# A change to a kernel

A Trainium2 kernel in raw Bass. Each change is traced through the code before it is run; then its result is given, and at the end why.

## The inputs

From the reference program:

~~~python
kernel_name = 'mk_seq_postln_d1_jaxref_r8_e687d2'
_drawn_inputs = setup_inputs
def setup_inputs(seed: int=0):
    np.random.seed(seed)
    _w = jnp.asarray
    def _L0_attn_setup():
        import jax, jax.numpy as jnp
        import numpy as np
        DIM = 128
        HEADS = 16
        HEAD_DIM = DIM // HEADS
        FEAT = 32
        B, N = (4, 512)
        def _elu1(x):
            return jnp.where(x > 0, x + 1.0, jnp.exp(x))
        key = jax.random.key(seed)
        k_x, k_qkv, k_proj, k_wo, k_bo = jax.random.split(key, 5)
        x = jax.random.normal(k_x, (B, N, DIM), dtype=jnp.float32)
        w_qkv = jax.random.normal(k_qkv, (DIM, 3 * DIM), dtype=jnp.float32) * (1.0 / np.sqrt(DIM))
        proj_matrix = jax.random.normal(k_proj, (HEADS, HEAD_DIM, FEAT), dtype=jnp.float32) * (1.0 / np.sqrt(HEAD_DIM))
        w_out = jax.random.normal(k_wo, (DIM, DIM), dtype=jnp.float32) * (1.0 / np.sqrt(DIM))
        b_out = jax.random.normal(k_bo, (DIM,), dtype=jnp.float32) * 0.01
        return {'x': x, 'w_qkv': w_qkv, 'proj_matrix': proj_matrix, 'w_out': w_out, 'b_out': b_out}
    _L0_attn_in = _L0_attn_setup()
    def _L0_ffn_setup():
        import jax, jax.numpy as jnp
        import numpy as np
        B, S, H, F, E = (4, 256, 128, 512, 8)
        key = jax.random.key(seed)
        ks = jax.random.split(key, 8)
        s = 1.0 / np.sqrt(H)
        sf = 1.0 / np.sqrt(F)
        return {'x': jax.random.normal(ks[0], (B, S, H), jnp.float32), 'wr': jax.random.uniform(ks[1], (H, E), jnp.float32, -s, s), 'br': jax.random.uniform(ks[2], (E,), jnp.float32, -s, s), 'w1': jax.random.uniform(ks[3], (E, H, F), jnp.float32, -s, s), 'b1': jax.random.uniform(ks[4], (E, F), jnp.float32, -s, s), 'w2': jax.random.uniform(ks[5], (E, F, H), jnp.float32, -sf, sf), 'b2': jax.random.uniform(ks[6], (E, H), jnp.float32, -sf, sf)}
    _L0_ffn_in = _L0_ffn_setup()
    _d = {'L0_attn_x': _L0_attn_in['x'], 'L0_attn_w_qkv': _L0_attn_in['w_qkv'], 'L0_attn_proj_matrix': _L0_attn_in['proj_matrix'], 'L0_attn_w_out': _L0_attn_in['w_out'], 'L0_attn_b_out': _L0_attn_in['b_out'], 'L0_ffn_wr': _L0_ffn_in['wr'], 'L0_ffn_br': _L0_ffn_in['br'], 'L0_ffn_w1': _L0_ffn_in['w1'], 'L0_ffn_b1': _L0_ffn_in['b1'], 'L0_ffn_w2': _L0_ffn_in['w2'], 'L0_ffn_b2': _L0_ffn_in['b2']}
    _x0 = _d['L0_attn_x']
    _d['L0_attn_x'] = jax.random.normal(jax.random.fold_in(jax.random.key(seed), 1), (4, 1024, 128), dtype=_x0.dtype)
    del _x0
    return _d
def setup_inputs(seed=0):
    import zlib
    import numpy as np
    out = dict(_drawn_inputs(seed))
    spreads = {}
    factors = {'L0_ffn_b1': 3.144}
    for name, (base, spread) in spreads.items():
        noise = np.random.default_rng([zlib.crc32(name.encode()), seed]).standard_normal(out[name].shape)
        drawn = base * np.exp(spread * noise) if base else spread * noise
        out[name] = jnp.asarray(drawn.astype(out[name].dtype))
    for name, factor in factors.items():
        out[name] = (out[name] * factor).astype(out[name].dtype)
    return out
~~~

## The kernel

This version passes the check below. Parts that the changes do not touch are left out, as marked.

~~~python
from contextlib import ExitStack
import concourse.bass as bass
from concourse import mybir
F32 = mybir.dt.float32
F32R = mybir.dt.float32r
BF16 = mybir.dt.bfloat16
I32 = mybir.dt.int32
ALU = mybir.AluOpType
ACT = mybir.ActivationFunctionType
AX = mybir.AxisListType
ENG = mybir.EngineType
P = 128
LN_EPS = 1e-5
DEN_EPS = 1e-8
def build(nc, x, w_qkv, proj, w_out, b_out, wr, br, w1, b1, w2, b2, out):
    B, N, D = x.shape
    H, HD, F = proj.shape
    E, _, FF = w1.shape
    T = B * N // P
    TB = N // P
    GT = 4
    G = T // GT
    NF = H * F
    C = NF // P
    HC = H // C
    CD = HC * HD
    FC = FF // P
# ... lines 28 to 31 left out
    assert D == P and C * P == NF and GT * P == 512 and FF == 512 and E == 8
# ... lines 33 to 37 left out
    with ctx:
        def sb(name, shape, dt=F32):
            return ctx.enter_context(nc.sbuf_tensor(name, shape, dt))
        def sem(name):
            return ctx.enter_context(nc.semaphore(name))
        pair = [ctx.enter_context(nc.psum_tensor(f"pair{i}", [P, 1024], F32)) for i in range(3)]
        bank = [pair[i // 2][:, (i % 2) * 512:(i % 2 + 1) * 512] for i in range(6)]
        bank += [ctx.enter_context(nc.psum_tensor(f"bank{i}", [P, 512], F32)) for i in range(6, 8)]
        ident = sb("ident", [P, P])
        before = sb("before", [P, P], BF16)
        ones_bf = sb("ones_bf", [P, P], BF16)
        head_mask = sb("head_mask", [P, H])
        wqkv_sb = sb("wqkv_sb", [P, 3 * D])
        proj_sb = sb("proj_sb", [P, F])
        proj_diag = sb("proj_diag", [P, H, F])
        wT = sb("wT", [P, 2, P])
        wq_part = sb("wq_part", [P, 2, NF], F32R)
        wkv_part = sb("wkv_part", [P, 2, NF + D + E], F32R)
        mean_of = sb("mean_of", [P, P])
# ... lines 57 to 68 left out
        wr_sb = sb("wr_sb", [P, E])
        br_sb = sb("br_sb", [P, E])
        WB = 6
        w1_slot = sb("w1_slot", [P, WB, FF])
        WX = FF + D + FC
        w2_sb = sb("w2_sb", [P, E * WX])
        w2_parts = w2_sb[:, :].rearrange("p (e x) -> p e x", e=E)
        b1_rows = sb("b1_rows", [E * FC, P])
# ... lines 77 to 79 left out
        x_all = sb("x_all", [P, T, D])
        xT_all = sb("xT_all", [P, 2, T * P], F32R)
        KB = 4
        kfeat = sb("kfeat", [P, KB, NF])
        VB = 2 * GT
        ksum = sb("ksum", [P, 2, NF])
# ... lines 86 to 144 left out
        xs_more = x_all[:, :, :].rearrange("p t d -> p (t d)")[:, 0:(NT - XS) * RW].rearrange("p (t w) -> p t w", w=RW)
# ... lines 146 to 156 left out
        proj_in = sem("proj_in")
        wr_in = sem("wr_in")
# ... lines 159 to 162 left out
        b1_turned = sem("b1_turned")
        b1_ready = sem("b1_ready")
# ... lines 165 to 174 left out
        w_feat_pre = sem("w_feat_pre")
        w_high = sem("w_high")
        w_low = sem("w_low")
        wr_mean = sem("wr_mean")
# ... lines 179 to 187 left out
        x_turned = sem("x_turned")
        xT_high = sem("xT_high")
        xT_low = sem("xT_low")
# ... lines 191 to 255 left out
        def reach(eng, s, count):
            if not isinstance(count, int) or count > 0:
                eng.wait_ge(s, count)
# ... lines 259 to 267 left out
        def product(out, weights, moving, spans, start=True):
            for w, m in ((0, 0), (0, 1), (1, 0)):
                for to, of in spans:
                    last = nc.tensor.matmul(out[:, to], weights[:, w, :], moving[:, m, of], start=(start and w + m == 0), stop=(w == 1))
            return last
        HALF = NF // 2
        UT, UB = T // 2, TB // 2
        def pair_sums(u):
            return u - (u + 1) // UB if u > 0 else 0
        def summed(u):
            return u % UB < UB - 1
        kv_spans = [(slice(0, HALF), slice(0, HALF)), (slice(512, 512 + HALF + D + E), slice(HALF, NF + D + E))]
        keys = [pair[i][:, :].rearrange("p (a f) -> p a f", a=2)[:, :, 0:HALF] for i in range(3)]
        values = [pair[i][:, 512 + HALF:512 + HALF + D + E] for i in range(3)]
        kvT_part = [pair[i][:, HALF:512] for i in range(3)]
        kv_bank, xT_bank = bank[6], bank[7]
        def kvT_pair(b):
            return ((b + 1) * TB + 4) % 3 if b < B - 1 else 2
        kexp = qexp
        hT = qfeat[:, 0, 2:4, :]
        q_bank = [bank[7], bank[0], bank[1], bank[2]]
        num_bank, den_bank = bank[3], bank[6]
        o_tiles = pair[2][:, :].rearrange("p (a f) -> p a f", a=2)[:, :, 0:2 * (D + E)].rearrange("p a (i f) -> p a i f", i=2)
        def rank_slots(g):
            return bank[5 if g < G - 3 else 7][:, 384:384 + (GT + 1) * E]
        xs_bank, h_bank, y_bank = bank[0], [bank[1], bank[2]], [bank[3], bank[6], bank[4], bank[5]]
        GA, GB = 4, 6
        NA, NB = [-((E * (P - 1) - g * GT * P) // P) for g in (GA, GB)]
        assert NA < XS < NB < NT and (NT - XS) * RW <= T * D and (NB - XS) * RW <= 2 * GT * D
        BATCHES = [range(i, i + 4) for i in range(0, 20, 4)] + [range(i, i + 3) for i in range(20, 29, 3)] + [range(29, 31), range(31, 33), range(33, 36)]
        ALONE = BATCHES[-1][-1] + 1
        assert ALONE == NT - 3
        LAST_OF = {tiles[-1]: j for j, tiles in enumerate(BATCHES)}
        NORMALISED_IN = {8: 0, 10: 1, 13: 2, 16: 3, 20: 4, 23: 5, 26: 6, 29: 7, 31: 8, 33: 9}
        STORED_FIRST = (2, 3, 3, 3, 3, 3, 3, 2, 1, 2, 3)
        def row_slot(t):
            return xs[:, t, :] if t < XS else xs_more[:, t - XS, :]
        block = ctx.enter_context(nc.Block())
        @block.sync
        def _(sp):
# ... lines 308 to 315 stand in the diff
            sp.dma_start(b1_rows[:, :], b1.rearrange("e (c p) -> (e c) p", p=P)).then_inc(b1_in, 16)
            load_x(1)
            sp.dma_start(bout_sb[:, :], b_out.rearrange("(a d) -> a d", a=1).to_broadcast([P, D])).then_inc(const_in, 16)
            sp.dma_start(br_sb[:, :], br.rearrange("(a d) -> a d", a=1).to_broadcast([P, E])).then_inc(const_in, 16)
            for g in range(2, G):
                load_x(g)
            empty_rows = sorted_rows.rearrange("(p n c r) w -> n p c (r w)", n=NPF, c=PC, r=PR)
            def prefill(n):
                sp.dma_start(empty_rows[n], pad_rows[:, :, :].rearrange("p r w -> p (r w)").unsqueeze(1).to_broadcast([P, PC, PR * RW])
                             ).then_inc(prefilled, 16)
            sp.wait_ge(pads_ready, 1)
            for n in range(NPF):
                prefill(n)
            for c in range(FC):
                sp.dma_start(w2_parts[:, :, c * D:(c + 1) * D], w2[:, c * P:(c + 1) * P, :].rearrange("e p h -> p e h")
                             ).then_inc(ffn_in, 16)
            sp.dma_start(w2_parts[:, :, FF:FF + D], b2.unsqueeze(0).to_broadcast([P, E, D])).then_inc(ffn_in, 16)
            w1_pieces = w1.rearrange("e h (c d) -> (e h c) d", d=P)
            def load_rows(t):
                reach(sp, xs_turned, t - XS + 1)
                at = offset(sp, ENG.SP, row_tab, t, E * CAP - P)
                sp.dma_start(row_slot(t), sorted_rows[bass.ds(at, P), :]).then_inc(xs_loaded[t % XS], 16)
            def load_weights(t):
                reach(sp, hid_pre, t - WB + 1)
                at = offset(sp, ENG.SP, e_tab, t, (E - 1) * FF, TAB_E)
                sp.dma_start(w1_slot[:, t % WB, :], w1_pieces[bass.ds(at, FF), :].rearrange("(p c) d -> p (c d)", c=FC)
                             ).then_inc(w1_loaded[t % WB], 16)
            for t in range(4):
                load_weights(t)
            for i in range(XR):
                sp.wait_ge(scattered[i], 16 * GT * len(range(i, GA, XR)))
            for t in range(4):
                load_rows(t)
            for t in range(4, WB):
                load_weights(t)
            for t in range(4, NA):
                load_rows(t)
            for t in range(WB, NA + 2):
                load_weights(t)
            for i in range(XR):
                sp.wait_ge(scattered[i], 16 * GT * len(range(i, GB, XR)))
            sp.wait_ge(res_ready, 2)
# ... lines 358 to 363 left out
            for i in range(XR):
                sp.wait_ge(scattered[i], 16 * GT * G // XR)
            sp.wait_ge(res_ready, G)
# ... lines 367 to 370 left out
            sp.wait_ge(stored, 16 * NT)
        @block.gpsimd
        def _(pool):
# ... lines 374 to 376 left out
            g_.memset(ident[:, :], 1.0).then_inc(zeroed, 1)
            g_.memset(head_mask[:, :], 1.0).then_inc(zeroed, 1)
            g_.memset(mean_of[:, :], 1.0 / D)
# ... lines 380 to 384 left out
            g_.affine_select(out=ident[:, :], in_=ident[:, :], compare_op=ALU.is_equal, fill=0.0, base=0,
                             pattern=[[-1, P]], channel_multiplier=1).then_inc(ident_ready, 1)
            g_.affine_select(out=head_mask[:, :], in_=head_mask[:, :], compare_op=ALU.is_ge, fill=0.0, base=0,
                             pattern=[[-HD, H]], channel_multiplier=1).then_inc(zeroed, 1)
# ... lines 389 to 391 left out
            g_.affine_select(out=head_mask[:, :], in_=head_mask[:, :], compare_op=ALU.is_ge, fill=0.0, base=HD - 1,
                             pattern=[[HD, H]], channel_multiplier=-1).then_inc(mask_ready, 1)
# ... lines 394 to 418 left out
            def residual_base(g):
                tiles = slice(g * GT, (g + 1) * GT)
                pool.wait_ge(x_turned, (g + 1) * GT)
                g_.tensor_tensor(x_all[:, tiles, :], x_all[:, tiles, :],
                                 bout_sb[:, :].unsqueeze(1).to_broadcast([P, GT, D]), ALU.add).then_inc(xb_done, 1)
            def score_base(g):
                tiles = slice(g * GT, (g + 1) * GT)
# ... lines 426 to 428 left out
                g_.tensor_tensor(x_score[:, tiles, :], vals[:, at:at + GT, D:D + E],
                                 bout_score[:, :].unsqueeze(1).to_broadcast([P, GT, E]), ALU.add).then_inc(xw_ready, 1)
            def inverse_deviation(g):
                par = g % 2
                pool.wait_ge(ve_ready, g + 1)
                reach(pool, x1_ready, g - 1)
# ... lines 435 to 443 left out
            def scatter(g, tiles):
# ... lines 445 to 450 left out
                for i in tiles:
# ... lines 452 to 460 left out
            def inverse_deviations(j):
                at = slice(BATCHES[j][0], BATCHES[j][-1] + 1)
# ... lines 463 to 469 left out
            def pair_sum(u):
                n = pair_sums(u)
                pool.wait_ge(k_done, 2 * u + 2)
                reach(pool, ksum_added, n - 1)
                at = 2 * u % KB
                g_.tensor_tensor(ksum[:, n % 2, :], kfeat[:, at, :], kfeat[:, at + 1, :], ALU.add).then_inc(ksum_ready, 1)
            for u in range(UT):
                if summed(u):
                    pair_sum(u)
                if u % 2:
                    score_base(u // 2)
            pool.wait_ge(const_in, 16 * 2)
            for g in range(G):
                residual_base(g)
            for s in range(G):
                group_step(s)
            scatter(G - 4, range(GT))
            token_numbers(G - 2)
            inverse_deviation(G - 2)
            scatter(G - 3, range(0, 2))
            token_numbers(G - 1)
            inverse_deviation(G - 1)
            scatter(G - 3, range(2, GT))
            scatter(G - 2, range(GT))
            scatter(G - 1, range(GT))
            inverse_deviations(0)
            for j, tiles in enumerate(BATCHES):
                half = STORED_FIRST[j]
                for t in tiles[0:half]:
                    store(t)
                if j + 1 < len(BATCHES):
                    inverse_deviations(j + 1)
                for t in tiles[half:]:
                    store(t)
            for t in range(ALONE, NT):
                store(t)
        @block.tensor
        def _(pe):
            mm = nc.tensor.matmul
            def keep_awake(n):
                for _ in range(n):
                    mm(bank[5][:, :], ones_bf[:, :], share[:, :].to_broadcast([P, 512]), start=True, stop=True)
            pe.wait_ge(ones_ready, 1)
            keep_awake(4)
            pe.wait_ge(ident_ready, 1)
# ... lines 515 to 546 stand in the diff
                    heads = slice(k * CD, (k + 1) * CD)
                    last = mm(kv_bank[heads, a * P:(a + 1) * P], weights(heads), feats[:, k * P:(k + 1) * P],
                              start=start, stop=stop, skip_group_check=True)
                return last
            def add_kv(t):
# ... lines 552 to 557 stand in the diff
                    add_to(1, lambda heads: ones_kv[:, :], kfeat[:, t % KB, :], False, False)
                add_to(0, lambda heads: vals[:, t % VB, heads], kfeat[:, t % KB, :], t % TB == 0, t % TB == TB - 1).then_inc(kv_added, 1)
            def add_pair_sum(u):
                n = pair_sums(u)
                pe.wait_ge(ksum_ready, n + 1)
                add_to(1, lambda heads: ones_kv[:, :], ksum[:, n % 2, :], False, False).then_inc(ksum_added, 1)
            def turn_kv(b):
                pe.wait_ge(kvT_kept, b + 1)
                pe.wait_ge(k_done, min((b + 1) * TB + 2, T))
                for a in range(2):
# ... lines 568 to 574 stand in the diff
                nc.tensor.transpose(bank[6][:, 0:E * FC], b1_rows[:, :], ident[0:E * FC, 0:E * FC]).then_inc(b1_turned, 1)
            def score_weights():
                pe.wait_ge(woutT_ready, 1)
                pe.wait_ge(wr_mid_ready, 1)
                mm(bank[4][:, P:P + E], woutT[:, :], wr_mid[:, :], start=True, stop=True)
                mm(bank[4][:, P + E:P + 2 * E], bout_col[:, :].to_broadcast([P, P]), wr_mid[:, :], start=True, stop=True).then_inc(wout_pre, 1)
            def q_chunk(g, k):
                n = g * C + k
                reach(pe, q_done, n - QB + 1)
                if n in (1, 2):
                    pe.wait_ge(k_done, T - 1)
                    pe.wait_ge(v_ready, T - 1)
                mm(q_bank[n % QB][:, :], ones_bf[:, :], share[:, :].to_broadcast([P, 512]), start=True, stop=False)
                product(q_bank[n % QB], wq_part[:, :, k * P:(k + 1) * P], xT_all[:, :, g * 512:(g + 1) * 512],
                        [(slice(0, 512), slice(0, 512))], start=False).then_inc(q_pre, 1)
            turn_group(0)
            other_weights()
            pe.wait_ge(pool_consts, 1)
            for u in range(UT + 3):
                if u == UT + 2:
                    q_chunk(0, 2)
                if u > UB and u % UB == 2:
                    turn_kv(u // UB - 1)
                if 0 <= u < UT:
                    keys_values(2 * u)
# ... lines 600 to 605 stand in the diff
                    if u == UT:
                        q_chunk(0, 0)
                    add_kv(2 * u - 2)
                    if (u - 1) % UB:
                        add_pair_sum(u - 2)
                    if u == UT:
                        q_chunk(0, 1)
                    add_kv(2 * u - 1)
            def attend(g):
                b = g * GT // TB
                pe.wait_ge(q_done, C * (g + 1))
                pe.wait_ge(kv_kept, B)
                reach(pe, attnT_ready, g)
                for a, done in ((1, den_pre), (0, attn_pre)):
                    for k in range(C):
                        heads = slice(k * CD, (k + 1) * CD)
                        at = (b * 2 + a) * D + k * CD
                        last = mm((den_bank, num_bank)[a == 0][heads, :], kv_diag[:, at:at + CD], qfeat[:, g % 2, k, :],
                                  start=True, stop=True, skip_group_check=True)
                    last.then_inc(done, 1)
            def stay_awake(n, out):
                for _ in range(n):
                    mm(out, ones_bf[:, :], share[:, :].to_broadcast([P, 512]), start=True, stop=True)
            def project(g):
                pe.wait_ge(attnT_ready, g + 1)
                reach(pe, res_ready, g)
                reach(pe, mid_ready, g)
                for i in range(GT):
                    last = mm(o_tiles[:, i // 2, i % 2, :], attnT[:, g % 2, i * P:(i + 1) * P], wout_sb[:, :],
                              start=True, stop=True)
                last.then_inc(out_pre, 1)
            def ranks(g):
                pe.wait_ge(onehot_ready, g + 1)
                reach(pe, next_ready, g)
                reach(pe, row_ready, g)
                if g < G - 3:
                    pe.wait_ge(mid_ready, g + 2)
                mm(rank_slots(g), before[:, :], onehot[:, :, :].rearrange("p i e -> p (i e)"), start=True, stop=False)
                for i in range(GT):
                    last = mm(rank_slots(g)[:, (i + 1) * E:(GT + 1) * E], ones_bf[:, :],
# ... lines 646 to 661 left out
            def weights_of(t):
                w_at[t] = offset(pe, ENG.PE, w_tab, t, (E - 1) * WX)
                if t == 0:
                    pe.wait_ge(ffn_in, 16 * (FC + 1))
            def turn(t):
                pe.wait_ge(xs_loaded[t % XS], 16 * (t // XS + 1))
                reach(pe, xsT_ready, t)
                nc.tensor.transpose(xs_bank[:, 0:P], row_slot(t)[:, 0:D], ident[:, :]).then_inc(xs_turned, 1)
            def up(t):
                pe.wait_ge(xsT_ready, t + 1)
                pe.wait_ge(w1_loaded[t % WB], 16 * (t // WB + 1))
                reach(pe, hT_ready, FC * (t - 1))
                for k in range(FC):
                    last = mm(h_bank[t % 2][:, k * P:(k + 1) * P], w1_slot[:, t % WB, k * P:(k + 1) * P], xsT[:, t % 2, :],
                              start=True, stop=True)
                last.then_inc(hid_pre, 1)
            def down(t):
# ... lines 679 to 683 left out
                reach(pe, yx_ready, t - 3)
                for k in range(FC):
                    pe.wait_ge(hT_ready, FC * t + k + 1)
                    last = mm(y_bank[t % 4][:, 0:D], hT[:, t % 2, k * P:(k + 1) * P],
                              w2_sb[:, bass.ds(w_at[t] + k * D, D)], start=(k == 0), stop=(k == FC - 1))
                last.then_inc(y_pre, 1)
            def tile_step(s):
                if s + 2 < NT:
                    turn(s + 2)
                    weights_of(s + 2)
                if s + 1 < NT:
                    up(s + 1)
                down(s)
            for s in range(G):
                group_step(s)
            pe.wait_ge(q_done, C * (G - 1) + 2)
            stay_awake(12, bank[0])
            project(G - 2)
            attend(G - 1)
            ranks(G - 3)
            stay_awake(3, bank[2])
            turn(0)
            weights_of(0)
            stay_awake(6, bank[2])
            up(0)
            turn(1)
            weights_of(1)
            stay_awake(6, bank[2])
            project(G - 1)
            up(1)
            turn(2)
            weights_of(2)
            down(0)
            ranks(G - 2)
            up(2)
            turn(3)
            weights_of(3)
            down(1)
            ranks(G - 1)
            up(3)
            turn(4)
            weights_of(4)
            down(2)
            for s in range(3, NT):
                tile_step(s)
# ... lines 729 to 743 stand in the diff
            def exp_keys(t):
                act.wait_ge(kv_pre, t + 1)
                reach(act, k_done, t - 2)
                e = kexp[:, t % 3, :].rearrange("p (a f) -> p a f", a=2)
                if t % 2:
                    a_.activation(e, keys[t % 3], ACT.Relu, bias=zero[:, :], scale=-1.0).then_inc(k_neg, 1)
                    act.wait_ge(k_neg, t // 2 + 1)
                    a_.activation(kexp[:, t % 3, :], kexp[:, t % 3, :], ACT.Exp, bias=zero[:, :], scale=-1.0).then_inc(k_exp, 1)
                else:
                    a_.activation(e, keys[t % 3], ACT.Exp).then_inc(k_exp, 1)
            def keep_values(t):
                if t >= VB:
                    act.wait_ge(kv_added, t - VB + 1)
                    act.wait_ge(xw_ready, (t - VB) // GT + 1)
                a_.copy(vals[:, t % VB, :], values[t % 3]).then_inc(v_ready, 1)
            def keep_kvT(b):
                act.wait_ge(kv_added, (b + 1) * TB)
                reach(act, kvT_turned, b)
                a_.copy(kvT[:, :], kv_bank[:, 0:2 * P]).then_inc(kvT_kept, 1)
            def exp_q(g, k):
                n = g * C + k
                act.wait_ge(q_pre, n + 1)
                reach(act, q_done, n - QB + 1)
# ... lines 767 to 775 stand in the diff
                if u == UT + 1:
                    exp_q(0, 0)
                    exp_q(0, 1)
                if u > UB and u % UB == 1:
                    keep_kvT(u // UB - 1)
                if 0 <= u < UT:
# ... lines 782 to 787 stand in the diff
                act.wait_ge(den_pre, g + 1)
                reach(act, rden_ready, g - 1)
                a_.activation(den_inv[:, g % 2, :], den_bank[:, :], ACT.Ln, bias=den_eps[:, :]).then_inc(log_ready, 1)
                act.wait_ge(log_ready, g + 1)
                a_.activation(den_inv[:, g % 2, :], den_inv[:, g % 2, :], ACT.Exp, bias=zero[:, :], scale=-1.0).then_inc(inv_ready, 1)
            def layer_norm(g):
                par = g % 2
                act.wait_ge(shift_ready, g + 1)
                act.wait_ge(number_ready, g + 1)
                for i in range(GT):
                    last = a_.activation(x1[:, g % XR, i, 0:D], res[:, par, i, :], ACT.Identity,
                                         bias=shift[:, par, i:i + 1], scale=rstd[:, par, i:i + 1])
                last.then_inc(x1_ready, 1)
            def group_step(s):
                if 0 < s < G:
                    exp_q(s, 0)
                    exp_q(s, 1)
                if s < G:
                    exp_q(s, 2)
                if 0 <= s - 3 < G:
                    layer_norm(s - 3)
                if 0 <= s - 1 < G:
                    inverse(s - 1)
                if s < G:
                    exp_q(s, 3)
            w_at = {}
            def keep_rows(t):
                act.wait_ge(xs_turned, t + 1)
                reach(act, hid_pre, t - 1)
                a_.copy(xsT[:, t % 2, :], xs_bank[:, 0:P]).then_inc(xsT_ready, 1)
                w_at[t] = offset(act, ENG.Activation, w_tab, t, (E - 1) * WX)
            def gelu(t):
                if t == 0:
                    act.wait_ge(b1_ready, 1)
                    act.wait_ge(attn_pre, G)
                reach(act, y_pre, t - 1)
                act.wait_ge(hid_pre, t + 1)
                for k in range(FC):
                    a_.activation(hT[:, t % 2, k * P:(k + 1) * P], h_bank[t % 2][:, k * P:(k + 1) * P], ACT.Gelu,
                                  bias=w2_sb[:, bass.ds(w_at[t] + (FF + D + k), 1)]).then_inc(hT_ready, 1)
            def tile_step(s):
                if s + 2 < NT:
                    keep_rows(s + 2)
                if s + 1 < NT:
                    gelu(s + 1)
            for s in range(G):
                group_step(s)
            layer_norm(G - 3)
            inverse(G - 1)
            keep_rows(0)
            a_.preload_act_table_set("gelu_and_others")
            gelu(0)
            keep_rows(1)
            layer_norm(G - 2)
            gelu(1)
            keep_rows(2)
            gelu(2)
            keep_rows(3)
            layer_norm(G - 1)
            gelu(3)
            keep_rows(4)
            for s in range(3, NT):
                tile_step(s)
            a_.preload_act_table_set("natural_log_exp_and_others")
            def inverse_deviation(n, tiles):
                at = slice(tiles[0] - ALONE, tiles[-1] + 1 - ALONE)
                act.wait_ge(mv3_ready, tiles[-1] + 1)
                a_.activation(log3[:, at], mv3[:, tiles[0]:tiles[-1] + 1, 1], ACT.Ln, bias=ln_eps[:, :]).then_inc(log3_ready, 1)
                act.wait_ge(log3_ready, n + 1)
                a_.activation(inv3[:, at], log3[:, at], ACT.Exp, bias=zero[:, :], scale=-0.5).then_inc(inv3_ready, 1)
            inverse_deviation(0, (NT - 3, NT - 2))
            inverse_deviation(1, (NT - 1,))
        @block.vector
        def _(dve):
            v = nc.vector
            dve.wait_ge(mask_ready, 1)
            dve.wait_ge(proj_in, 16)
            v.tensor_tensor(proj_diag[:, :, :], proj_sb[:, :].unsqueeze(1).to_broadcast([P, H, F]),
                            head_mask[:, :].unsqueeze(2).to_broadcast([P, H, F]), ALU.mult).then_inc(proj_ready, 1)
# ... lines 867 to 876 stand in the diff
            v.tensor_copy(wkv_part[:, 0, NF + D:NF + D + E], wr_mid[:, :]).then_inc(wr_high, 1)
# ... lines 878 to 886 stand in the diff
                e, f, k = [a.rearrange("p (a f) -> p a f", a=2) if a is not keys[t % 3] else a
                           for a in (kexp[:, t % 3, :], kfeat[:, t % KB, :], keys[t % 3])]
                dve.wait_ge(k_exp, t + 1)
                if t % 2 == 0:
                    v.tensor_scalar(kexp[:, t % 3, :], kexp[:, t % 3, :], 1.0, None, ALU.min).then_inc(k_min, 1)
                    dve.wait_ge(k_min, t // 2 + 1)
                if t > TB and t % TB == 4:
                    keep_kv(t // TB - 1)
                reach(dve, kv_added, t - KB + 1)
                if t >= KB and summed((t - KB) // 2):
                    dve.wait_ge(ksum_ready, pair_sums((t - KB) // 2) + 1)
                dve.wait_ge(v_ready, t + 1)
                if t % 2:
                    v.scalar_tensor_tensor(f, k, 0.0, e, ALU.max, ALU.add).then_inc(k_done, 1)
                else:
                    v.scalar_tensor_tensor(f, k, 1.0, e, ALU.add, ALU.max).then_inc(k_done, 1)
            def keep_kv(b):
# ... lines 904 to 912 stand in the diff
            v.tensor_copy(wout_sb[:, D:D + E], bank[4][:, P:P + E]).then_inc(wout_ready, 1)
            v.tensor_copy(bout_score[:, :], bank[4][:, P + E:P + 2 * E]).then_inc(wout_ready, 1)
            dve.wait_ge(pool_consts, 1)
            dve.wait_ge(const_in, 16 * 2)
            for u in range(UT):
# ... lines 918 to 923 stand in the diff
                n = g * C + k
                dve.wait_ge(q_exp, n + 1)
                reach(dve, attn_pre, g - 1)
                v.scalar_tensor_tensor(qfeat[:, g % 2, k, :], q_bank[n % QB][:, :], 1.0, qexp[:, (n + 2) % QB, :],
                                       ALU.max, ALU.min).then_inc(q_done, 1)
            q_features(0, 0)
            q_features(0, 1)
            keep_kv(B - 1)
            def newton_first(g):
                dve.wait_ge(inv_ready, g + 1)
                v.scalar_tensor_tensor(newton[:, :], den_bank[:, :], DEN_EPS, den_inv[:, g % 2, :],
                                       ALU.add, ALU.mult).then_inc(newton_ready, 1)
            def newton_second(g):
                dve.wait_ge(newton_ready, g + 1)
                v.scalar_tensor_tensor(newton[:, :], newton[:, :], 2.0, den_inv[:, g % 2, :],
                                       ALU.subtract, ALU.mult).then_inc(rden_ready, 1)
            def normalise(g):
                dve.wait_ge(rden_ready, g + 1)
                dve.wait_ge(attn_pre, g + 1)
                reach(dve, out_pre, g - 1)
                v.scalar_tensor_tensor(attnT[:, g % 2, :], num_bank[:, :], -1.0, newton[:, :],
                                       ALU.mult, ALU.mult).then_inc(attnT_ready, 1)
            def add_x(g):
                dve.wait_ge(out_pre, g + 1)
                dve.wait_ge(xb_done, g + 1)
                reach(dve, x1_ready, g - 1)
                v.tensor_tensor(res[:, g % 2, :, :].rearrange("p (a i) d -> p a i d", a=2), o_tiles[:, :, :, 0:D],
                                x_all[:, g * GT:(g + 1) * GT, :].rearrange("p (a i) d -> p a i d", a=2), ALU.add).then_inc(res_ready, 1)
            def add_x_score(g):
                dve.wait_ge(xw_ready, g + 1)
                v.tensor_tensor(mid_score[:, g % 2, :, :].rearrange("p (a i) d -> p a i d", a=2), o_tiles[:, :, :, D:D + E],
                                x_score[:, g * GT:(g + 1) * GT, :].rearrange("p (a i) d -> p a i d", a=2),
                                ALU.add).then_inc(mid_ready, 1)
            def statistics(g, i):
                dve.wait_ge(res_ready, g + 1)
                v.bn_stats(stats[:, i, :], res[:, g % 2, i, :]).then_inc(stats_ready, 1)
            def moments(g, i):
                dve.wait_ge(stats_ready, GT * g + i + 1)
                v.bn_aggr(mean_var[:, g % 2, i, :], stats[:, i, :]).then_inc(mv_ready, 1)
            def add_epsilon(g):
                dve.wait_ge(mv_ready, GT * (g + 1))
                v.tensor_scalar(var_eps[:, g % 2, :], mean_var[:, g % 2, :, 1], LN_EPS, None, ALU.add).then_inc(ve_ready, 1)
            def shift_of(g):
                par = g % 2
                dve.wait_ge(rstd_ready, g + 1)
                reach(dve, x1_ready, g - 1)
# ... lines 970 to 993 left out
            def choose(g):
                dve.wait_ge(tops_counted, g + 1)
                reach(dve, rank_pre, g)
# ... lines 997 to 1000 left out
            def row_numbers(g):
                dve.wait_ge(rank_pre, g + 1)
                reach(dve, next_ready, g)
# ... lines 1004 to 1069 left out
            def used_rows(start):
                tab().tensor_tensor(used_i[:, :], next_row[0:1, :], start[0:1, :], ALU.subtract).then_inc(tab_step, 1)
# ... lines 1072 to 1075 left out
            def ends_passed(ends, tiles, n):
                tab().tensor_tensor(past[:, tiles, :], tile_no[:, tiles].unsqueeze(2).to_broadcast([1, n, E - 1]),
                                    ends[:, 1:E].unsqueeze(1).to_broadcast([1, n, E - 1]), ALU.is_ge).then_inc(tab_step, 1)
            def experts_of(tiles):
                tab().tensor_reduce(t_expert[:, tiles], past[:, tiles, :], AX.X, ALU.add).then_inc(tab_step, 1)
            def jumps_of(tiles, n):
                tab().tensor_tensor(past_jump[:, tiles, :], past[:, tiles, :],
                                    jump[:, :].unsqueeze(1).to_broadcast([1, n, E - 1]), ALU.mult).then_inc(tab_step, 1)
            def sum_jumps(tiles):
                tab().tensor_reduce(t_jump[:, tiles], past_jump[:, tiles, :], AX.X, ALU.add).then_inc(tab_step, 1)
            def first_weights_of(tiles):
                tab().tensor_scalar(e_tab[:, tiles], t_expert[:, tiles], float(FF), None, ALU.mult).then_inc(tab_step, 1)
            def offsets_of(tiles):
                tab().tensor_scalar(w_tab[:, tiles], t_expert[:, tiles], float(WX), None, ALU.mult).then_inc(tab_step, 1)
# ... lines 1090 to 1094 left out
            def add_bias(t):
                row = row_slot(t)[:, 0:D]
                dve.wait_ge(yx_ready, t + 1)
                v.tensor_tensor(row, row, w2_sb[:, bass.ds(w_at[t] + FF, D)], ALU.add).then_inc(res3_ready, 1)
# ... lines 1099 to 1104 left out
            def add_row_epsilon(t):
                tiles = BATCHES[LAST_OF[t]]
                at = slice(tiles[0], t + 1)
                dve.wait_ge(mv3_ready, t + 1)
                v.tensor_scalar(ve3[:, at], mv3[:, at, 1], LN_EPS, None, ALU.add).then_inc(ve3_ready, 1)
            def normalise_tile(t, j):
                row = row_slot(t)[:, 0:D]
                dve.wait_ge(rstd3_ready, j + 1)
                v.tensor_scalar(row, row, mv3[:, t, 0:1], rstd3[:, t:t + 1], ALU.subtract, ALU.mult).then_inc(y_ready, 1)
# ... lines 1114 to 1117 left out
            def weights_of(t):
                if t == 0:
                    dve.wait_ge(ffn_in, 16 * (FC + 1))
                if t < NT:
                    w_at[t] = offset(dve, ENG.DVE, w_tab, t, (E - 1) * WX)
# ... lines 1123 to 1134 left out
            first, second, rest = slice(0, NA), slice(NA, NB), slice(NB, NT)
# ... lines 1136 to 1159 left out
            tab().tensor_tensor(first_tiles[:, :], tiles_end[:, 1:E + 1], tiles_end[:, 0:E], ALU.subtract).then_inc(tab_step, 1)
# ... lines 1161 to 1214 left out
            tab().tensor_tensor(left[:, :], tiles_f[:, :], first_tiles[:, :], ALU.subtract).then_inc(tab_step, 1)
# ... lines 1216 to 1234 left out
            tab().tensor_tensor(second_tiles[:, :], second_end[:, 1:E + 1], second_end[:, 0:E], ALU.subtract).then_inc(tab_step, 1)
# ... lines 1236 to 1240 left out
            tab().tensor_tensor(kept[:, :], both_tiles[:, 0:E - 1], first_tiles[:, 1:E], ALU.subtract).then_inc(tab_step, 1)
# ... lines 1242 to 1268 left out
            tab().tensor_tensor(left[:, :], tiles_f[:, :], both_tiles[:, :], ALU.subtract).then_inc(tab_step, 1)
# ... lines 1270 to 1272 left out
            tab().tensor_tensor(kept[:, :], tiles_f[:, 0:E - 1], both_tiles[:, 1:E], ALU.subtract).then_inc(tab_step, 1)
# ... lines 1274 to 1303 left out
            def root_first(n, tiles):
                dve.wait_ge(inv3_ready, n + 1)
                at = slice(tiles[0] - ALONE, tiles[-1] + 1 - ALONE)
                v.scalar_tensor_tensor(var_inv[:, at], mv3[:, tiles[0]:tiles[-1] + 1, 1], LN_EPS, inv3[:, at],
                                       ALU.add, ALU.mult).then_inc(root_step, 1)
            def root_second(n, tiles):
                dve.wait_ge(root_step, 3 * n + 1)
                at = slice(tiles[0] - ALONE, tiles[-1] + 1 - ALONE)
                v.scalar_tensor_tensor(half_less[:, at], var_inv[:, at], -0.5, inv3[:, at], ALU.mult, ALU.mult).then_inc(root_step, 1)
            def root_third(n, tiles):
                dve.wait_ge(root_step, 3 * n + 2)
                at = slice(tiles[0] - ALONE, tiles[-1] + 1 - ALONE)
                v.scalar_tensor_tensor(rstd3[:, tiles[0]:tiles[-1] + 1], half_less[:, at], 1.5, inv3[:, at],
                                       ALU.add, ALU.mult).then_inc(root_step, 1)
            def normalise_alone(t, n):
                row = row_slot(t)[:, 0:D]
                dve.wait_ge(root_step, 3 * n + 3)
                v.tensor_scalar(row, row, mv3[:, t, 0:1], rstd3[:, t:t + 1], ALU.subtract, ALU.mult).then_inc(y_ready, 1)
# ... lines 1322 to 1369 left out
~~~

## The check

Each version is built for the chip and then run in the instruction-level simulator with its race detector on. The run must end, and the outputs must be finite and agree with the reference within bounds. A version can fail by a data race, a semaphore race, a deadlock, NaN or inf, wrong values, a read of memory that it has not written, or a refusal by the build. The simulator fills memory that was never written with NaN and refuses most reads of bytes that still belong to an earlier tile.

## Change 1, to the kernel above

~~~diff
--- before.py
+++ after.py
@@ -308,8 +308,6 @@
             def load_x(g):
                 sp.dma_start(x_all[:, g * GT:(g + 1) * GT, :], x_groups[g]).then_inc(x_loaded[g], 16)
             sp.dma_start(wqkv_sb[:, :], w_qkv).then_inc(w_in, 16)
-            sp.dma_start(proj_sb[:, :], proj.rearrange("h d f -> (h d) f")).then_inc(proj_in, 16)
-            sp.dma_start(wr_sb[:, :], wr).then_inc(wr_in, 16)
             load_x(0)
             sp.dma_start(wout_sb[:, 0:D], w_out).then_inc(wout_in, 16)
             sp.dma_start(bout_col[:, :], b_out.rearrange("(d a) -> d a", a=1)).then_inc(wout_in, 16)
@@ -515,32 +513,33 @@
             pe.wait_ge(w_in, 16)
             for i in range(2):
                 nc.tensor.transpose(bank[0][:, i * P:(i + 1) * P], wqkv_sb[:, i * D:(i + 1) * D], ident[:, :]).then_inc(w_turned, 1)
-            keep_awake(1)
+            pe.wait_ge(wr_in, 16)
+            mm(bank[3][:, 0:E], mean_of[:, :], wr_sb[:, :], start=True, stop=True).then_inc(wr_mean, 1)
             pe.wait_ge(w_turn_kept, 1)
             pe.wait_ge(proj_ready, 1)
-            def feature_weights(i, out):
-                mm(out, wT[:, i, :], proj_diag[:, :, :].rearrange("p h f -> p (h f)"), start=True, stop=True).then_inc(w_feat_pre, 1)
-            feature_weights(1, bank[2][:, :])
-            pe.wait_ge(wr_in, 16)
-            mm(bank[3][:, 0:E], mean_of[:, :], wr_sb[:, :], start=True, stop=True).then_inc(wr_mean, 1)
+            def feature_weights(i, out, heads):
+                mm(out, wT[:, i, :], proj_diag[:, heads, :].rearrange("p h f -> p (h f)"), start=True, stop=True).then_inc(w_feat_pre, 1)
+            feature_weights(1, bank[1][:, 0:HALF], slice(0, H // 2))
+            feature_weights(1, bank[2][:, 0:HALF], slice(H // 2, H))
             def turn_group(g):
                 pe.wait_ge(x_loaded[g], 16)
-                reach(pe, xT_low, g)
+                reach(pe, xT_low, g + 1 if g else 0)
                 for i in range(GT):
-                    nc.tensor.transpose(xT_bank[:, i * P:(i + 1) * P], x_all[:, g * GT + i, :], ident[:, :]).then_inc(x_turned, 1)
+                    to = bank[5] if g == 0 and i >= GT // 2 else xT_bank
+                    nc.tensor.transpose(to[:, i * P:(i + 1) * P], x_all[:, g * GT + i, :], ident[:, :]).then_inc(x_turned, 1)
             def keys_values(t):
                 if t == 0:
-                    pe.wait_ge(w_high, 2)
-                    pe.wait_ge(w_low, 2)
+                    pe.wait_ge(w_high, 3)
+                    pe.wait_ge(w_low, 3)
                     pe.wait_ge(wr_high, 1)
                     pe.wait_ge(wr_low, 1)
-                pe.wait_ge(xT_high, t // GT + 1)
-                pe.wait_ge(xT_low, t // GT + 1)
+                parts = 1 if t < GT // 2 else t // GT + 2
+                pe.wait_ge(xT_high, parts)
+                pe.wait_ge(xT_low, parts)
                 reach(pe, k_done, t - 2)
                 reach(pe, v_ready, t - 2)
                 if t == 2:
                     pe.wait_ge(wout_ready, 2)
-                    pe.wait_ge(w_low, 3)
                 product(pair[t % 3], xT_all[:, :, t * P:(t + 1) * P], wkv_part, kv_spans).then_inc(kv_pre, 1)
             def add_to(a, weights, feats, start, stop):
                 for k in range(C):
@@ -552,6 +551,9 @@
                 b = t // TB
                 pe.wait_ge(k_done, t + 1)
                 pe.wait_ge(v_ready, t + 1)
+                if t == 0:
+                    pe.wait_ge(w_high, 4)
+                    pe.wait_ge(w_low, 4)
                 if t % TB == 0:
                     reach(pe, kvT_kept, b)
                 if not summed(t // 2):
@@ -568,7 +570,6 @@
                     last = nc.tensor.transpose(kvT_part[kvT_pair(b)][:, a * P:(a + 1) * P], kvT[:, a * P:(a + 1) * P], ident[:, :])
                 last.then_inc(kvT_turned, 1)
             def other_weights():
-                feature_weights(0, bank[5][:, :])
                 pe.wait_ge(wout_in, 16 * 2)
                 nc.tensor.transpose(bank[4][:, 0:P], wout_sb[:, 0:D], ident[:, :]).then_inc(wout_turned, 1)
                 pe.wait_ge(b1_in, 16)
@@ -600,6 +601,9 @@
                     if u == 0:
                         score_weights()
                     keys_values(2 * u + 1)
+                    if u == 0:
+                        pe.wait_ge(b1_ready, 1)
+                        feature_weights(0, kv_bank[:, :], slice(0, H))
                 if u % 2 == 0 and u // 2 + 1 < G:
                     turn_group(u // 2 + 1)
                 if 0 <= u - 1 < UT:
@@ -729,15 +733,22 @@
         @block.scalar
         def _(act):
             a_ = nc.scalar
+            act.dma_start(proj_sb[:, :], proj.rearrange("h d f -> (h d) f")).then_inc(proj_in, 16)
+            act.dma_start(wr_sb[:, :], wr).then_inc(wr_in, 16)
             a_.preload_act_table_set("natural_log_exp_and_others")
             act.wait_ge(w_turned, 2)
             a_.copy(wT[:, :, :].rearrange("p a b -> p (a b)"), bank[0][:, 0:2 * P]).then_inc(w_turn_kept, 1)
             act.wait_ge(ident_ready, 1)
             a_.copy(wkv_part[:, 0, NF:NF + D], wqkv_sb[:, 2 * D:3 * D]).then_inc(w_high, 1)
-            def high_weights(part, of):
-                a_.copy(part[:, 0, 0:NF], of).then_inc(w_high, 1)
-            act.wait_ge(w_feat_pre, 1)
-            high_weights(wkv_part, bank[2][:, :])
+            def high_weights(n, part, cols, of):
+                act.wait_ge(w_feat_pre, n)
+                a_.copy(part[:, 0, cols], of).then_inc(w_high, 1)
+            high_weights(1, wkv_part, slice(0, HALF), bank[1][:, 0:HALF])
+            high_weights(2, wkv_part, slice(HALF, NF), bank[2][:, 0:HALF])
+            def keep_xT_half(i):
+                tiles = slice(i * 2 * P, (i + 1) * 2 * P)
+                act.wait_ge(x_turned, (i + 1) * GT // 2)
+                a_.copy(xT_all[:, 0, tiles], (xT_bank, bank[5])[i][:, tiles]).then_inc(xT_high, 1)
             def keep_xT(g):
                 act.wait_ge(x_turned, (g + 1) * GT)
                 a_.copy(xT_all[:, 0, g * 512:(g + 1) * 512], xT_bank[:, :]).then_inc(xT_high, 1)
@@ -767,9 +778,8 @@
                 if n in (0, 2, 3):
                     act.wait_ge(k_done, (T - 2, 0, T - 1, T)[n])
                 a_.activation(qexp[:, (n + 2) % QB, :], q_bank[n % QB][:, :], ACT.Exp, bias=minus_one[:, :]).then_inc(q_exp, 1)
-            keep_xT(0)
-            act.wait_ge(w_feat_pre, 2)
-            high_weights(wq_part, bank[5][:, :])
+            keep_xT_half(0)
+            keep_xT_half(1)
             act.wait_ge(wout_turned, 1)
             a_.copy(woutT[:, :], bank[4][:, 0:P]).then_inc(woutT_ready, 1)
             for u in range(UT + 2):
@@ -782,6 +792,8 @@
                     for t in (2 * u, 2 * u + 1):
                         exp_keys(t)
                         keep_values(t)
+                    if u == 0:
+                        high_weights(3, wq_part, slice(0, NF), kv_bank[:, :])
                 if u % 2 == 0 and u // 2 + 1 < G:
                     keep_xT(u // 2 + 1)
             def inverse(g):
@@ -867,10 +879,9 @@
             dve.wait_ge(w_high, 1)
             v.tensor_tensor(wkv_part[:, 1, NF:NF + D], wqkv_sb[:, 2 * D:3 * D], wkv_part[:, 0, NF:NF + D].bitcast(F32),
                             ALU.subtract).then_inc(w_low, 1)
-            def low_weights(part, of):
-                v.tensor_tensor(part[:, 1, 0:NF], of, part[:, 0, 0:NF].bitcast(F32), ALU.subtract).then_inc(w_low, 1)
-            dve.wait_ge(w_high, 2)
-            low_weights(wkv_part, bank[2][:, :])
+            def low_weights(n, part, cols, of):
+                dve.wait_ge(w_high, n)
+                v.tensor_tensor(part[:, 1, cols], of, part[:, 0, cols].bitcast(F32), ALU.subtract).then_inc(w_low, 1)
             dve.wait_ge(wr_mean, 1)
             v.tensor_tensor(wr_mid[:, :], wr_sb[:, :], bank[3][:, 0:E], ALU.subtract).then_inc(wr_mid_ready, 1)
             dve.wait_ge(wr_mid_ready, 1)
@@ -878,9 +889,15 @@
             dve.wait_ge(wr_high, 1)
             v.tensor_tensor(wkv_part[:, 1, NF + D:NF + D + E], wr_mid[:, :], wkv_part[:, 0, NF + D:NF + D + E].bitcast(F32),
                             ALU.subtract).then_inc(wr_low, 1)
+            low_weights(2, wkv_part, slice(0, HALF), bank[1][:, 0:HALF])
+            low_weights(3, wkv_part, slice(HALF, NF), bank[2][:, 0:HALF])
+            def low_part_half(i):
+                tiles = slice(i * 2 * P, (i + 1) * 2 * P)
+                dve.wait_ge(xT_high, i + 1)
+                v.tensor_tensor(xT_all[:, 1, tiles], (xT_bank, bank[5])[i][:, tiles], xT_all[:, 0, tiles].bitcast(F32), ALU.subtract).then_inc(xT_low, 1)
             def low_part(g):
                 cols = slice(g * 512, (g + 1) * 512)
-                dve.wait_ge(xT_high, g + 1)
+                dve.wait_ge(xT_high, g + 2)
                 v.tensor_tensor(xT_all[:, 1, cols], xT_bank[:, :], xT_all[:, 0, cols].bitcast(F32),
                                 ALU.subtract).then_inc(xT_low, 1)
             def features(t):
@@ -904,9 +921,8 @@
                 dve.wait_ge(kvT_turned, b + 1)
                 v.tensor_tensor(kv_diag[:, b * 2 * D:(b + 1) * 2 * D], kvT_part[kvT_pair(b)], block_mask[:, :],
                                 ALU.mult).then_inc(kv_kept, 1)
-            low_part(0)
-            dve.wait_ge(w_high, 3)
-            low_weights(wq_part, bank[5][:, :])
+            low_part_half(0)
+            low_part_half(1)
             dve.wait_ge(b1_turned, 1)
             v.tensor_copy(w2_parts[:, :, FF + D:WX], bank[6][:, 0:E * FC].rearrange("p (e c) -> p e c", e=E)).then_inc(b1_ready, 1)
             dve.wait_ge(wout_pre, 1)
@@ -918,6 +934,8 @@
                 if u >= 0:
                     features(2 * u)
                     features(2 * u + 1)
+                if u == 0:
+                    low_weights(4, wq_part, slice(0, NF), kv_bank[:, :])
                 if u % 2 == 0 and u // 2 + 1 < G:
                     low_part(u // 2 + 1)
             def q_features(g, k):
~~~

### Trace

1. The hunks, in the diff's order.
 - sync: the `proj_sb` and `wr_sb` DMAs leave this queue (`proj_in`, `wr_in`).
 - tensor prologue: one `keep_awake` is gone. The `wr_mean` matmul (bank 3) moves ahead of the `w_turn_kept` and `proj_ready` waits. `feature_weights(1)` is split over bank 1 and bank 2, 256 columns each. `turn_group(0)` is split over bank 7 and bank 5. `keys_values` has new counts.
 - `add_kv(0)`: new waits for `w_high` 4 and `w_low` 4.
 - `other_weights`: `feature_weights(0)` is removed. It reappears at u = 0 into `kv_bank` (bank 6) after a `b1_ready` wait.
 - scalar: two DMAs, `high_weights(n, ...)`, `keep_xT_half`, and `high_weights(3)` at u = 0.
 - vector: `low_weights(n, ...)` moved after `wr_low`, `low_part_half`, `low_part` waiting g+2, and `low_weights(4)` at u = 0.

2. Sizes. H = 16, F = 32, NF = 512, HALF = 256, T = 32, TB = 8, GT = 4, G = 8, UT = 16, UB = 4, C = 4. Bank map: pair 0 = banks 0, 1; pair 1 = banks 2, 3; pair 2 = banks 4, 5; `kv_bank` = 6; `xT_bank` = 7. `proj_diag[:, slice(0, 8), :]` is 8*32 = 256 columns, matching `bank[1][:, 0:HALF]`. The other half matches `bank[2][:, 0:HALF]`, and `slice(0, H)` gives 512 for `kv_bank`, one full bank. All three shapes agree.

3. Moved DMAs. ScalarE is a legal HWDGE issuer, as the Trainium skill's DMA page says; there is no cast. The readers wait: `dve.wait_ge(proj_in, 16)` before `proj_diag`, and `pe.wait_ge(wr_in, 16)` before the mean matmul. The DVE reads `wr_sb` only after `dve.wait_ge(wr_mean, 1)`, which follows that PE wait. Each semaphore has one DMA, so 16 is the full count. Closed.

4. Is `mean_of` written before the earlier matmul reads it? Its memset carries no increment. Previously the read followed `proj_ready`, hence `mask_ready`; now it follows `ident_ready`. The memset precedes the `affine_select` that raises `ident_ready` in Pool program order. The Trainium skill's GPSIMD page says each core starts instruction N+1 only after its own share of N, and that an instruction completes when all eight cores are done. So completion of the ident select implies every core has finished its `mean_of` share. The PE took `pe.wait_ge(ident_ready, 1)` before. The lines between (380 to 384) are not shown, but they do not alter that order. Closed.

5. Counts on the weight semaphores. `w_feat_pre`: bank 1 half gives 1, bank 2 half gives 2, the q matrix gives 3. `w_high`: the value columns give 1, then `high_weights(1)`, `(2)`, `(3)` give 2, 3, 4. `w_low`: value 1, `low_weights(2)`, `(3)`, `(4)` give 2, 3, 4. `low_weights(n)` waits `w_high` n, so each low part follows its own high part. `keys_values(0)` waits 3 and 3, covering all of `wkv_part` but not `wq_part`, which it does not read. Only ScalarE increments `w_high`, and only VectorE increments `w_low`. Closed.

6. Bank conflicts in the prologue. The PE writes bank 1, then bank 2; ScalarE reads bank 1 after count 1, while the PE is in bank 2. VectorE reads bank 1 after `w_high` 2, when ScalarE's bank 1 read is complete, and bank 2 after `w_high` 3. Bank 0 is read for `wT` before `w_turn_kept`. Bank 3 is read for `wr_mid`, followed by `wr_low`. `keys_values(0)` overwrites banks 0 and 1 and `keys_values(1)` overwrites banks 2 and 3. `pe.wait_ge(w_low, 3)` and `pe.wait_ge(wr_low, 1)` come first. No overlap.

7. The split of group 0. Transposes i = 0, 1 go to bank 7 columns 0:256; i = 2, 3 go to bank 5 columns 256:512. `keep_xT_half(0)` waits `x_turned` (1)*4//2 = 2 and reads bank 7; half 1 waits 4 and reads `bank[5][:, 256:512]`. The indices match. `low_part_half(i)` waits `xT_high` i+1, so ScalarE in bank 5 can overlap VectorE in bank 7 only. The earlier `keep_awake` writes of bank 5 are PE writes, which land in issue order, and no engine reads them.

8. Who protects bank 5 and bank 7 next? Bank 5 is overwritten by `keys_values(2)` (pair 2). There `parts` = 2//4 + 2 = 2, since 2 is not below GT//2, so it waits `xT_low` 2, after both reads. Bank 4 in the same pair is covered by `wout_ready` 2, whose second increment follows the two DVE copies. ScalarE's `woutT` copy preceded `score_weights`. Bank 7 is overwritten by `turn_group(1)`, which waits `xT_low` 2. For group 4 the wait is 5; after group 3 the count is 2+3 = 5. For group 7 it is 8, and group 6 leaves 8. The formula holds.

9. Reads of `xT_all`. t = 0, 1: parts 1, columns 0:256 present. t = 3: parts 2. t = 4: parts 3, and group 1 raises the counts to 3. t = 31: 7+2 = 9, the last value. `low_part(1)` waits `xT_high` 3, which is group 1. `q_chunk` runs from u = 16 on. By `q_chunk(0, 0)` the PE has waited for 9, so later groups are also covered. `x_turned` totals are unchanged, so `residual_base` is unaffected.

10. Bank 6. Its prior content is the b1 transpose; VectorE copies it and raises `b1_ready`. The PE waits `pe.wait_ge(b1_ready, 1)` before `feature_weights(0, kv_bank...)`. ScalarE reads after `w_feat_pre` 3, VectorE after `w_high` 4. The next PE writer of bank 6 is `add_kv(0)` at u = 1, which waits `w_high` 4 and `w_low` 4. No conflict.

11. Does the new matmul leave `has_written` bits that spoil the accumulation? It sets bits on all 512 columns. `add_kv(0)` is `summed(0)`, so it issues only `add_to(0, ..., t % TB == 0, ...)` with start true, for k = 0..3 on quadrants 0..3. The Trainium skill's PSUM page says such a matmul clears the whole bank on its quadrants, so columns P:2P are clear as well. The first a = 1 addition is `add_pair_sum(0)` at u = 2. It overwrites, as required. Within a = 0, each chunk k touches its own quadrant.

12. Deadlock, by hand. PE: `wr_mean`; waits `w_turn_kept` (ScalarE, needs only `w_turned`) and `proj_ready` (VectorE's first work); features; transposes; `wout_turned`; b1 transpose; `keys_values(0)`. ScalarE: highs 1 and 2, both halves, `woutT`. VectorE: `w_high` 1, `wr_mean`, lows 2 and 3, both halves, b1 copy, then `wout_pre`. The PE reaches `score_weights` needing only `woutT_ready` and `wr_mid_ready`, both available, so `wout_pre` comes. At u = 0 `keys_values(1)` and the `b1_ready` wait need nothing that is later on VectorE. ScalarE finishes tiles 0 and 1, then meets `w_feat_pre` 3. VectorE finishes features 0 and 1, then meets `w_high` 4. `turn_group(1)` needs only `xT_low` 2. At u = 1 `add_kv(0)` needs `w_low` 4, which needs only ScalarE's copy. No cycle.

13. Later reads of `wT` and `proj_diag`. `feature_weights(0)` now reads them at u = 0. No printed line rewrites either after the prologue; whether an unprinted view reuses them cannot be settled here. The PE first reads `wq_part` in `q_chunk(0, 0)` at u = 16, long after its `w_low` 4 wait. Leaving the low part out of the t = 2 wait is harmless, since bank 5 no longer holds weights.

14. Operand legality. `part[:, 0, cols]` stays an F32R write on ScalarE, and the low part reads it through `bitcast(F32)` with one PSUM input. The same holds for `low_part_half`. No GpSimd operand touches PSUM.

15. Weighing. No fault was found. The riskiest new access is the weight product in `kv_bank`, between the b1 copy and the accumulation. It is closed by `pe.wait_ge(b1_ready, 1)` before it and `pe.wait_ge(w_low, 4)` after it. The early `mean_of` read is next, closed by `ident_ready`. The forecast is that the version passes.

Verdict before the run: it passes the check (chance of passing: 91 in 100).

### Result

The version passed the check. It also gave the right result on a Trainium2 chip.

## Why change 1 passed

A near version failed with a data race:

~~~text
PsumBankConflict: PSUM bank conflict (core 0): Activation READ(bank7) and the earlier PE WRITE(bank7) both use PSUM bank 7, partitions 0-31, and nothing orders them: the earlier instruction is PE instruction #13 and engine Activation is only synchronized with PE instructions through #11.
Prior Instruction I-1183 :  PE Matmult out=[dt.float32@bank7_set+384:[[512, 128], [1, 128]]] in=[dt.float32@ident_set:[[128, 128], [1, 128]], dt.float32@x_all_set+384:[[4096, 128], [1, 128]]] start_tensor_calc=True stop_tensor_calc=True is_transpose=True tile_size=(128, 128) tile_position=(0, 0)  update:S[x_turned]++1
[cut]
~~~

From that version to this one (the hunks that bear on the fault; 4 others are left out):

~~~diff
--- before.py
+++ after.py
@@ -526,5 +526,6 @@
                 reach(pe, xT_low, g + 1 if g else 0)
                 for i in range(GT):
-                    nc.tensor.transpose(xT_bank[:, i * P:(i + 1) * P], x_all[:, g * GT + i, :], ident[:, :]).then_inc(x_turned, 1)
+                    to = bank[5] if g == 0 and i >= GT // 2 else xT_bank
+                    nc.tensor.transpose(to[:, i * P:(i + 1) * P], x_all[:, g * GT + i, :], ident[:, :]).then_inc(x_turned, 1)
             def keys_values(t):
                 if t == 0:
@@ -748,5 +749,5 @@
                 tiles = slice(i * 2 * P, (i + 1) * 2 * P)
                 act.wait_ge(x_turned, (i + 1) * GT // 2)
-                a_.copy(xT_all[:, 0, tiles], xT_bank[:, tiles]).then_inc(xT_high, 1)
+                a_.copy(xT_all[:, 0, tiles], (xT_bank, bank[5])[i][:, tiles]).then_inc(xT_high, 1)
             def keep_xT(g):
                 act.wait_ge(x_turned, (g + 1) * GT)
@@ -894,5 +895,5 @@
                 tiles = slice(i * 2 * P, (i + 1) * 2 * P)
                 dve.wait_ge(xT_high, i + 1)
-                v.tensor_tensor(xT_all[:, 1, tiles], xT_bank[:, tiles], xT_all[:, 0, tiles].bitcast(F32), ALU.subtract).then_inc(xT_low, 1)
+                v.tensor_tensor(xT_all[:, 1, tiles], (xT_bank, bank[5])[i][:, tiles], xT_all[:, 0, tiles].bitcast(F32), ALU.subtract).then_inc(xT_low, 1)
             def low_part(g):
                 cols = slice(g * 512, (g + 1) * 512)
~~~

The easiest place to break was the halved copy of group 0's transposes. `keep_xT_half(0)` waits `x_turned` 2 and reads at once, while the PE goes on with i = 2 and 3. The line that keeps this right is `to = bank[5] if g == 0 and i >= GT // 2 else xT_bank`, with `(xT_bank, bank[5])[i][:, tiles]` in both readers.

The near version sent all four transposes to `xT_bank`. Its message names a ScalarE read of bank 7 against PE instruction #13, writing at column 384, hence i = 3. ScalarE was synchronized only through #11, which fits i = 1. The columns differ, but the bank and partitions 0-31 are shared. The message and the Trainium skill's PSUM page give the same rule: order engines per bank and quadrant, not per address.

Bank 5 is then safe because `keys_values(2)` waits `xT_low` 2, and bank 7 because `turn_group(1)` waits the same count.

The b1 transpose of this version uses bank 6, and `pe.wait_ge(b1_ready, 1)` guards that bank's next write.

The trace in hindsight. The forecast was right. Step 7 decided it, by placing the two halves in different banks; step 8 closed the reuse of both, and its counts recount correctly (5 for group 4, 8 for group 7). Step 12 is false where it says "`turn_group(1)` needs only `xT_low` 2": it also waits `x_loaded[1]` 16, a DMA that depends on none of the compute engines, so no cycle follows. Step 5 holds where it says that the waits for 3 and 3 cover all of `wkv_part`: VectorE writes its last E columns before `low_weights(2)` and `(3)`, and the `wr_high` and `wr_low` waits, which `keys_values(0)` also has, cover them too. Step 13 rested on left-out lines for `wT` and `proj_diag`; the pass shows no race there in the simulator. Step 4 passed over left-out Pool lines, and its early `mean_of` read raised no report.

To carry over. When a wait is lowered so that a copy starts on part of a PSUM bank, check whether the PE still writes other columns of that bank and quadrants. If so, the lowered wait does not order the copy with those writes: wait for the last of them, or give the parts separate banks, each with its own wait before reuse.
